# A change to a kernel

A Trainium2 kernel in raw Bass. Each change is traced through the code before it is run; then its result is given, and at the end why.

## The kernel

This version passes the check below. Parts that the changes do not touch are left out, as marked.

~~~python
from contextlib import ExitStack
import numpy as np
import concourse.bass as bass
from concourse import mybir
P = 128
F32 = mybir.dt.float32
F32R = mybir.dt.float32r
BF16 = mybir.dt.bfloat16
U32 = mybir.dt.uint32
I32 = mybir.dt.int32
ALU = mybir.AluOpType
ACT = mybir.ActivationFunctionType
AX = mybir.AxisListType
MIX = 0.6
EPS = 1e-5
def build(nc, x, ctx, g_xattn, g_ffn, mix_w, mix_b, wg, W, bias, out):
    B, S, H = x.shape
    D = ctx.shape[2]
    E = W.shape[0]
    N = B * S
    T = N // P
    K = H // P
    DC = D // P
    TB = S // P
    GR = 4
    NG = T // GR
    assert (K, TB, DC, E) == (8, 8, 2, 8) and T % GR == 0
    ROW = H + 16
    TOK, SQ, TH, MEAN, VAR, LG = H, H + 1, H + 2, H + 3, H + 4, H + 8
    RX = 16
    RTH = 4
    LEAD = 6
    Q, NB, QW = 4, 4, H // 4
    RING = 3
    TURN = 2 * RING
    SLOTS = -(-(2 * (E - 1) + N // P) // TURN) * TURN
    TAB = SLOTS + TURN
    HALVES = 2 * E
    HALF = H // 2
    NOBODY = 2 * N
    WR = 4
# ... lines 42 to 44 left out
    table = nc.dram_tensor("table", [E * N, ROW], F32, kind="Internal").ap()
    sj_row = nc.dram_tensor("sj_row", [B, S], F32, kind="Internal").ap()
    SCORED_BEHIND = {0: (2, 0, 2), 1: (2, 2, 4), 2: (3, 0, 2), 3: (3, 2, 4), 4: (4, 0, 2), 5: (4, 2, 3), 6: (4, 3, 4),
# ... lines 48 to 50 left out
    with st:
        def sb(name, shape, dt=F32, where=st):
            return where.enter_context(nc.sbuf_tensor(name, shape, dt))
        def sem(name):
            return st.enter_context(nc.semaphore(name))
# ... lines 56 to 59 left out
        gates = sb("gates", [P, 3])
# ... lines 61 to 68 left out
        wcol = sb("wcol", [P, 2 * DC])
        wj_bc = sb("wj_bc", [P, DC, P])
        wg_sb = sb("wg_sb", [P, K, E])
        si_half = sb("si_half", [P, T])
        sj_col = sb("sj_col", [P, T])
# ... lines 74 to 112 left out
        with zone:
            even_weights = sb("even_weights", [P, 2, K, H], F32, zone)
            xr = sb("xr", [P, RX, ROW], F32, zone)
            th = sb("th", [P, RTH, H], F32, zone)
            ctx_in = sb("ctx_in", [P, 2, GR * D], F32, zone)
            ctx_tr = sb("ctx_tr", [P, GR, DC, P], F32, zone)
            sj = sb("sj", [P, 2, P, TB], F32, zone)
            xc_tr = sb("xc_tr", [P, 2, K, P], F32, zone)
            zone_end = nc.sbuf_base
        w_row = even_weights[:, 0, 0, 0:2 * D]
        all_products = even_weights[:, :, :, :].rearrange("p a k o -> p (a k o)")[:, 2 * D:]
        lower_f, ones = th[:, RTH - 1, 0:P], th[:, RTH - 2, 0:P]
        after_start, start_by_slot = [ctx_tr[:, :, :, :].rearrange("p c d n -> p (c d n)")[:, TAB * E * j:TAB * E * (j + 1)]
                                      .rearrange("p (s e) -> p s e", e=E) for j in range(2)]
        sj_flat = sj[:, 0, :, :].rearrange("p n c -> p (n c)")
        end_by_slot = sj_flat[:, 0:TAB * E].rearrange("p (s e) -> p s e", e=E)
        n_begun, newest, nth, base, not_last, used, kinds = [
            sj_flat[:, TAB * (E + j):TAB * (E + j + 1)] for j in range(7)]
        wt = sb("wt", [P, 4, 2, K, HALF], F32R)
        rows = sb("rows", [P, RING, ROW])
        xb = sb("xb", [P, 2, NB, QW])
# ... lines 134 to 137 left out
        pair = [st.enter_context(nc.psum_tensor(f"pair{i}", [P, 2 * HALF], F32)) for i in range(4)]
        xt_ps, out_ps = pair[0:2], pair[0:2]
        cut_a, cut_b = pair[2], pair[3]
        lgt_ps, small = pair[3][0:E, 0:HALF].rearrange("e (r n) -> e r n", r=GR), pair[3][:, HALF:2 * HALF]
        lg_ps = small[:, 0:GR * E].rearrange("p (r e) -> p r e", e=E)
        rank_ps = small[:, 64:64 + GR * E].rearrange("p (r e) -> p r e", e=E)
        tot_ps = pair[3][:, 0:E]
        lgt = bias_bc[0:E, 1, 0:HALF].rearrange("e (r n) -> e r n", r=GR)
        gates_landed = sem("gates_landed")
        wcol_landed = sem("wcol_landed")
        w_row_landed = sem("w_row_landed")
        wg_landed = sem("wg_landed")
        bias_landed = sem("bias_landed")
# ... lines 151 to 160 left out
        dve_passed = sem("dve_passed")
        act_passed = sem("act_passed")
        ones_ready = sem("ones_ready")
        masks_ready = sem("masks_ready")
        tanh_ready = sem("tanh_ready")
        scales_ready = sem("scales_ready")
        wj_ready = sem("wj_ready")
        ctx_turned = sem("ctx_turned")
        ctx_copied = sem("ctx_copied")
        sj_summed = sem("sj_summed")
        sj_col_ready = sem("sj_col_ready")
        sj_stored = sem("sj_stored")
        sj_landed = sem("sj_landed")
        ln_b_ready = sem("ln_b_ready")
        sj_ready = sem("sj_ready")
        si_ready = sem("si_ready")
        raw_ready = sem("raw_ready")
        mv_ready = sem("mv_ready")
        tok_ready = sem("tok_ready")
        th_ready = sem("th_ready")
        lin_ready = sem("lin_ready")
        xc_ready = sem("xc_ready")
        sq_ready = sem("sq_ready")
        xc_turned = sem("xc_turned")
        xc_copied = sem("xc_copied")
        routed = sem("routed")
        lgt_copied = sem("lgt_copied")
        by_token = sem("by_token")
        hot_ready = sem("hot_ready")
        ranked = sem("ranked")
        pos_ready = sem("pos_ready")
# ... lines 192 to 204 left out
        rec_ready = sem("rec_ready")
        mean_part = sem("mean_part")
        gate_part = sem("gate_part")
        gate_ready = sem("gate_ready")
        rb_ready = sem("rb_ready")
        base_ready = sem("base_ready")
        summed = sem("summed")
        finished = sem("finished")
        block = st.enter_context(nc.Block())
        def ctx_home(g):
            return pair[(2, 0)[g]]
        def ctx_turned_home(g):
            return xc_tr[:, 1, :, :].rearrange("p (c d) n -> p c d n", c=GR) if g else ctx_tr[:, :, :, :]
        def sj_sum(g):
            return ctx_home(g)[:, 0:HALF].rearrange("p (c n) -> p c n", c=GR)
        def slot_of(t):
            return t % RX
        def tile_of(rows_of, t):
            return rows_of[t // TB, t % TB]
        def group_of(rows_of, g):
            return rows_of[g // 2, g % 2]
        def in_blocks(rows_of, q):
            return rows_of[:, QW * q:QW * (q + 1)].rearrange("(b i) c -> i b c", b=NB)
        def blocked(tile):
            return tile.rearrange("p b (k j) -> p k b j", j=32)
        def turned(ps):
            return ps[:, :].rearrange("p (k b i) -> p k b i", k=K, b=NB)
        def load_blocks(engine, row0, u):
            for q in (0, 2, 1, 3):
                engine.dma_start(xb[32 * q:32 * (q + 1), u % 2, :, :],
                                 in_blocks(table[bass.ds(row0, P), :], q)).then_inc(xb_landed[u % 2], 16)
        def load_rows(engine, row0, u, place):
            engine.dma_start(rows[:, bass.ds(place, 1), :].rearrange("p a h -> p (a h)"),
                             table[bass.ds(row0, P), :]).then_inc(rows_landed[u % 2], 16)
        @block.sync
        def _(sp):
            for g in range(2):
                sp.dma_start(ctx_in[:, g, :], group_of(ctx_t, g)).then_inc(ctx_landed[g], 16)
            for t in range(4):
                sp.dma_start(xr[:, t, 0:H], tile_of(x_t, t)).then_inc(x_landed[t], 16)
            def load_context(g):
                if g < 4:
                    sp.wait_ge(ctx_turned, g - 1)
                sp.wait_ge(si_ready, g - 1)
                sp.dma_start(ctx_in[:, g % 2, :], group_of(ctx_t, g)).then_inc(ctx_landed[g % 2], 16)
            def spread_scores(b):
                sp.wait_ge(sj_col_ready, 2 * b)
                sp.dma_start(sj_row[b:b + 1, :].rearrange("a (p c) -> (a p) c", c=TB),
                             sj_col[:, TB * b:TB * (b + 1)]).then_inc(sj_stored, 16)
                sp.wait_ge(sj_stored, 16 * b)
                if b > 1:
                    sp.wait_ge(th_ready, TB * (b - 1))
                sp.dma_start(sj[:, b % 2, :, :].rearrange("p n c -> p (n c)"),
                             sj_row[b:b + 1, :].to_broadcast([P, S])).then_inc(sj_landed, 16)
            sp.dma_start(wg_sb[:, :, :], wg.rearrange("(k p) e -> p k e", p=P)).then_inc(wg_landed, 16)
            for t in range(4, 6):
                sp.dma_start(xr[:, t, 0:H], tile_of(x_t, t)).then_inc(x_landed[t], 16)
            for g in (2, 3):
                load_context(g)
# ... lines 264 to 271 left out
            def load_piece(e, m):
                for q in (0, 2, 1, 3):
                    sp.dma_start(w_raw[32 * q:32 * (q + 1), m % WR, :, :],
                                 in_blocks(W[e, P * m:P * (m + 1), :], q)).then_inc(w_landed[m % WR], 16)
            def load_piece_of(n, m):
                w_rows = W.rearrange("e o h -> (e o) h")
                for q in (0, 2, 1, 3):
                    sp.dma_start(w_raw[32 * q:32 * (q + 1), m, :, :],
                                 in_blocks(w_rows[bass.ds(HALF * n + P * m, P), :], q)).then_inc(w_landed[m], 16)
            for t in range(RX, T):
                if t in (18, 20):
# ... lines 283 to 299 left out
            def row_of(t):
                return sp.value_load(slot_tab[0:1, 2, t:t + 1], min_val=0, max_val=E * N - P)
            load_blocks(sp, row_of(1), 1)
            load_rows(sp, row_of(1), 1, 1)
# ... lines 304 to 339 left out
        def _(pool):
            steps = [0]
            def link(ins):
                steps[0] += 1
                ins.then_inc(pool_step, 1)
                pool.wait_ge(pool_step, steps[0])
            def settled(done, value):
                pool.wait_ge(done, value)
                pool.sem_inc(pool_passed, 1)
# ... lines 349 to 373 left out
            def of_group(g, col):
                s = slot_of(GR * g)
                return xr[:, s:s + GR, col:col + 1].rearrange("p r a -> p (r a)")
            def norm_some(t0, n):
                s, some = slot_of(t0), slice(t0, t0 + n)
                def of_some(col):
                    return xr[:, s:s + n, col:col + 1].rearrange("p r a -> p (r a)")
                pool.wait_ge(mv_ready, t0 + n)
                link(nc.gpsimd.tensor_scalar(ln_v[:, 0:n], of_some(VAR), EPS, None, ALU.add))
                link(nc.gpsimd.tensor_tensor(ln_r[:, 0:n], ln_v[:, 0:n], minus_half[:, 0:n], ALU.pow))
                link(nc.gpsimd.tensor_scalar(ln_na[:, 0:n], ln_r[:, 0:n], nc_ln[:, 0:1], -1.0, ALU.mult, ALU.add))
                link(nc.gpsimd.tensor_tensor(ln_ma[:, some], of_some(MEAN), ln_na[:, 0:n], ALU.mult))
                link(nc.gpsimd.tensor_scalar(ln_a[:, some], ln_r[:, 0:n], c_ln[:, 0:1], 1.0, ALU.mult, ALU.add))
            def tokens(g):
                nc.gpsimd.iota(of_group(g, TOK).bitcast(I32), [[1, GR]],
                               base=S * (g // 2) + GR * (g % 2), channel_multiplier=TB).then_inc(tok_ready, 1)
            def norm_scalars(g):
                norm_some(GR * g, GR)
                tokens(g)
            def shift(t):
                pool.wait_ge(th_ready, t + 1)
                nc.gpsimd.tensor_scalar(ln_b[:, t:t + 1], xr[:, slot_of(t), TH:TH + 1], nc2h[:, 0:1],
                                        ln_ma[:, t:t + 1], ALU.mult, ALU.add).then_inc(ln_b_ready, 1)
            def linear(t):
                s = slot_of(t)
                pool.wait_ge(ln_b_ready, t + 1)
                nc.gpsimd.tensor_scalar(xr[:, s, 0:H], xr[:, s, 0:H], ln_a[:, t:t + 1], ln_b[:, t:t + 1],
                                        ALU.mult, ALU.add).then_inc(lin_ready, 1)
            def store(t):
                s = slot_of(t)
                pool.wait_ge(pos_ready, t // GR + 1)
                pool.wait_ge(tok_ready, t // GR + 1)
                pool.wait_ge(sq_ready, t + 1)
                nc.gpsimd.indirect_dma_start(
                    out=table, out_offset=bass.IndirectOffsetOnAxis(ap=pos[:, t:t + 1], axis=0),
                    in_=xr[:, s, :], in_offset=None,
                    bounds_check=E * N - 1, oob_is_err=False).then_inc(row_stored[s], 16)
# ... lines 411 to 430 left out
            def slot_scalars(u, n, k, k2):
                settled(rows_landed[k2], 16 * n + 16)
                nc.gpsimd.tensor_scalar(scal[:, k, 0:1], rows[:, k, SQ:SQ + 1], 1.0 / H, EPS,
                                        ALU.mult, ALU.add).then_inc(var_ready, 1)
                nc.gpsimd.tensor_scalar(scal[:, k, 1:2], rows[:, k, TH:TH + 1], c2h[:, 0:1], c2[:, 0:1],
                                        ALU.mult, ALU.add).then_inc(mean_part, 1)
                settled(var_ready, u + 1)
                nc.gpsimd.tensor_tensor(scal[:, k, 2:3], scal[:, k, 0:1], minus_half[:, 0:1],
                                        ALU.pow).then_inc(rstd_ready, 1)
                settled(mean_part, u + 1)
                nc.gpsimd.tensor_tensor(scal[:, k, 3:4], scal[:, k, 1:2], rows[:, k, MEAN:MEAN + 1], ALU.add)
                settled(esum_ready, u + 1)
                nc.gpsimd.tensor_tensor(scal[:, k, 5:6], scal[:, k, 4:5], minus_one[:, :], ALU.pow).then_inc(rec_ready, 1)
# ... lines 444 to 448 left out
                settled(rb_ready, u + 1)
                nc.gpsimd.tensor_tensor(rows[:, k, 0:H], rows[:, k, 0:H], rb[:, :], ALU.add).then_inc(base_ready, 1)
            slot_scalars(0, 0, 0, 0)
            pool.wait_ge(slots_told, 1)
            pool.wait_ge(limits_told, 1)
            def slot(t, r, i):
                slot_scalars(t + 1, RING * i + (r + 1) // 2, (r + 1) % RING, (r + 1) % 2)
                if r > 1:
                    settled(out_stored[r % 2], 16 * RING * i + 16 * (r // 2))
                else:
                    with pool.If(i > 0):
                        settled(out_stored[r % 2], 16 * RING * i)
# ... lines 461 to 463 left out
                nc.gpsimd.indirect_dma_start(
                    out=out_rows,
                    out_offset=bass.IndirectOffsetOnAxis(ap=scatter_row[:, r % RING:r % RING + 1], axis=0),
                    in_=rows[:, r % RING, 0:H], in_offset=None,
                    bounds_check=N - 1, oob_is_err=False).then_inc(out_stored[r % 2], 16)
            with pool.Fori(0, SLOTS // TURN) as i:
# ... lines 470 to 487 left out
            for k in range(2):
                pool.wait_ge(xb_landed[k], 64 * ((filled + (4 - k)) // 2))
        @block.scalar
        def _(act):
            def settled(done, value):
                act.wait_ge(done, value)
                act.sem_inc(act_passed, 1)
            def context_copy(g):
                act.wait_ge(ctx_turned, g + 1)
                nc.scalar.activation(ctx_turned_home(g).rearrange("p c d n -> p (c d n)"), ctx_home(g)[:, :],
                                     ACT.Copy).then_inc(ctx_copied, 1)
            def first_scores(g):
                act.wait_ge(sj_summed, g + 1)
                nc.scalar.activation(sj[:, 0, :, GR * g:GR * (g + 1)].rearrange("p n c -> p c n"),
                                     sj_sum(g), ACT.Identity, bias=gates[:, 2:3]).then_inc(sj_ready, 1)
            def half_tanh(t):
                b = t // TB
                if b:
                    act.wait_ge(sj_landed, 16 * b)
                else:
                    act.wait_ge(sj_ready, 2)
                act.wait_ge(si_ready, t // GR + 1)
                act.wait_ge(mv_ready, t + 1)
                if t >= RTH:
                    act.wait_ge(xc_ready, t - RTH + 1)
                    act.wait_ge(sq_ready, t - RTH + 1)
                nc.scalar.activation(th[:, t % RTH, :], sj[:, b % 2, :, :].rearrange("p n c -> p (n c)"),
                                     ACT.Tanh, bias=si_half[:, t:t + 1], scale=0.5,
                                     accum_out=xr[:, slot_of(t), TH:TH + 1]).then_inc(th_ready, 1)
            def square(t):
                act.wait_ge(xc_ready, t + 1)
                nc.scalar.activation(th[:, t % RTH, :], xr[:, slot_of(t), 0:H], ACT.Square,
                                     accum_out=xr[:, slot_of(t), SQ:SQ + 1]).then_inc(sq_ready, 1)
            def copy_turned(t):
                act.wait_ge(xc_turned, t + 1)
                if t >= 2:
                    act.wait_ge(routed, t - 1)
                nc.scalar.activation(xc_tr[:, t % 2, :, :].rearrange("p k n -> p (k n)"), xt_ps[t % 2][:, :],
                                     ACT.Copy).then_inc(xc_copied, 1)
            def logits_copy(g):
                act.wait_ge(routed, GR * (g + 1))
                if g:
                    act.wait_ge(by_token, g)
                nc.scalar.activation(lgt, lgt_ps, ACT.Copy).then_inc(lgt_copied, 1)
            with nc.allow_non_contiguous_dma(reason="512 weights, once, as columns"):
                act.dma_start(wcol[:, :], mix_w.rearrange("a (c p) -> p (a c)", p=P)).then_inc(wcol_landed, 16)
            act.dma_start(gates[:, 0:1], g_xattn.unsqueeze(0).to_broadcast([P, 1])).then_inc(gates_landed, 16)
            act.dma_start(gates[:, 1:2], g_ffn.unsqueeze(0).to_broadcast([P, 1])).then_inc(gates_landed, 16)
            act.dma_start(gates[:, 2:3], mix_b.unsqueeze(0).to_broadcast([P, 1])).then_inc(gates_landed, 16)
            act.dma_start(w_row, mix_w.to_broadcast([P, 2 * D])).then_inc(w_row_landed, 16)
            for g in range(2):
                context_copy(g)
            act.wait_ge(gates_landed, 48)
            nc.scalar.activation(th2[:, :], gates[:, 0:2], ACT.Tanh).then_inc(tanh_ready, 1)
            for g in range(2):
                first_scores(g)
            for t in range(RTH - 1):
                half_tanh(t)
            for t in range(T):
                g, r = t // GR, t % GR
                if r == 1 and g > 0:
                    logits_copy(g - 1)
                if t:
                    square(t - 1)
                copy_turned(t)
                if t + RTH - 1 < T:
                    half_tanh(t + RTH - 1)
            square(T - 1)
            logits_copy(NG - 1)
            def cut_high(n, m, place, ps):
                act.wait_ge(w_turned, WR * n + m + 1)
                nc.scalar.activation(
                    wt[:, bass.ds(place, 1), 0, :, P * m:P * (m + 1)].rearrange("p a k o -> p (a k) o"),
                    ps[:, :].rearrange("p (k o) -> p k o", k=K), ACT.Copy).then_inc(w_hi_ready, 1)
            def xt_high(u, k, ps):
                act.wait_ge(xb_turned, u + 1)
                nc.scalar.activation(xt[:, bass.ds(k, 1), 0, :, :].rearrange("p a k n -> p (a k n)"), ps[:, :],
                                     ACT.Copy).then_inc(xt_hi_ready, 1)
            def scalar_of(k, j):
                return scal[:, bass.ds(k, 1), j:j + 1].rearrange("p a b -> p (a b)")
            def exp_sum(u, k):
                settled(rstd_ready, u + 1)
                nc.scalar.activation(ez[:, :], rows[:, bass.ds(k, 1), LG:LG + E].rearrange("p a e -> p (a e)"), ACT.Exp,
                                     scale=scalar_of(k, 2), accum_out=scalar_of(k, 4)).then_inc(esum_ready, 1)
            def scaled_bias(u, k, e, par):
                settled(bias_landed, 16 * e + 16)
                settled(gate_ready, u + 1)
                if not isinstance(u, int):
                    settled(base_ready, u)
                nc.scalar.activation(rb[:, :], bias_bc[:, bass.ds(par, 1), :].rearrange("p a h -> p (a h)"),
                                     ACT.Identity, bias=scalar_of(k, 3), scale=scalar_of(k, 6)).then_inc(rb_ready, 1)
            for m in range(4):
                cut_high(0, m, 0, (cut_a, pair[1])[m % 2])
# ... lines 581 to 589 left out
            with act.Fori(0, SLOTS // TURN) as i:
                for r in range(TURN):
                    t = TURN * i + r
                    def table_of(j, u, top):
                        return act.value_load(slot_tab[0:1, j, bass.ds(u, 1)], min_val=0, max_val=top)
                    work = table_of(0, t, 3)
                    with act.If(work > 0):
# ... lines 597 to 610 left out
                        if r == 0:
                            with act.If(i > 0):
                                settled(out_stored[1], 16 * RING * i)
                            with act.Else():
                                act.nop()
                        else:
                            settled(out_stored[(r - 1) % 2], 16 * RING * i + 16 * ((r - 1) // 2) + 16)
                        load_rows(act, table_of(2, t + 2, E * N - P), r, behind)
# ... lines 619 to 621 left out
        def _(dve):
            steps = [0]
            def link(ins):
                steps[0] += 1
                ins.then_inc(dve_step, 1)
                dve.wait_ge(dve_step, steps[0])
            def mark(ins):
                steps[0] += 1
                ins.then_inc(dve_step, 1)
                return steps[0]
            def after(step):
                dve.wait_ge(dve_step, step)
            def settled(done, value):
                dve.wait_ge(done, value)
                dve.sem_inc(dve_passed, 1)
            dve.wait_ge(wcol_landed, 16)
            for c in range(DC):
                last = nc.vector.tensor_copy(wj_bc[:, c, :], wcol[:, DC + c:DC + c + 1].to_broadcast([P, P]))
            last.then_inc(wj_ready, 1)
            def products_at(n):
                return all_products[:, D * n:D * (n + 1)]
            def score(g, c0, c1):
                dve.wait_ge(ctx_landed[g % 2], 16 * (g // 2 + 1))
                for c in range(c0, c1):
                    ctx_of = ctx_in[:, g % 2, D * c:D * (c + 1)]
                    t = GR * g + c
                    last = nc.vector.scalar_tensor_tensor(
                        out=products_at(t), in0=ctx_of, scalar=0.5, in1=w_row[:, 0:D],
                        op0=ALU.mult, op1=ALU.mult, accum_out=si_half[:, t:t + 1])
                    if g > 1:
                        last = nc.vector.scalar_tensor_tensor(
                            out=products_at(T + t - TB), in0=ctx_of, scalar=1.0, in1=w_row[:, D:2 * D],
                            op0=ALU.mult, op1=ALU.mult, accum_out=sj_col[:, t:t + 1])
                if c1 < GR:
                    return
                if g > 1:
                    link(last)
                    nc.vector.tensor_scalar(sj_col[:, GR * g:GR * (g + 1)], sj_col[:, GR * g:GR * (g + 1)],
                                            gates[:, 2:3], None, ALU.add).then_inc(sj_col_ready, 1)
                    dve.sem_inc(si_ready, 1)
                else:
                    last.then_inc(si_ready, 1)
            def stats(t):
                s = slot_of(t)
                dve.wait_ge(x_landed[s], 16 * (t // RX + 1))
                for h in range(2):
                    last = nc.vector.bn_stats(raw[:, t % 2, h, :], xr[:, s, HALF * h:HALF * (h + 1)])
                last.then_inc(raw_ready, 1)
            def moments(t):
                dve.wait_ge(raw_ready, t + 1)
                nc.vector.bn_aggr(xr[:, slot_of(t), MEAN:MEAN + 2],
                                  raw[:, t % 2, :, :].rearrange("p a b -> p (a b)")).then_inc(mv_ready, 1)
            def add_tanh(t):
                s = slot_of(t)
                dve.wait_ge(lin_ready, t + 1)
                nc.vector.scalar_tensor_tensor(out=xr[:, s, 0:H], in0=th[:, t % RTH, :], scalar=c2[:, 0:1],
                                               in1=xr[:, s, 0:H], op0=ALU.mult, op1=ALU.add).then_inc(xc_ready, 1)
            def per_expert(ap):
                return ap.unsqueeze(2).to_broadcast([P, GR, E])
            def choose(g):
                s, lg = slot_of(GR * g), lg_ps
                dve.wait_ge(by_token, g + 1)
                link(nc.vector.reduce_max(top[:, :], lg, AX.X))
                link(nc.vector.tensor_tensor(pick[:, :, :], lg, per_expert(top[:, :]), ALU.is_equal))
                link(nc.vector.tensor_tensor(pick[:, :, :], pick[:, :, :],
                                             iota_pick[:, :].unsqueeze(1).to_broadcast([P, GR, E]), ALU.mult))
                link(nc.vector.reduce_max(top_pick[:, :], pick[:, :, :], AX.X))
                nc.vector.tensor_tensor(xr[:, s:s + GR, LG:LG + E], lg, per_expert(top[:, :]), ALU.subtract)
                nc.vector.tensor_tensor(onehot[:, g % 2, :, :], pick[:, :, :], per_expert(top_pick[:, :]),
                                        ALU.is_equal).then_inc(hot_ready, 1)
            def position(g):
                hot = onehot[:, g % 2, :, :]
                dve.wait_ge(hot_ready, g + 1)
                link(nc.vector.reduce_sum(hot_sum[:, :], hot.rearrange("p r e -> p e r"), AX.X))
                dve.wait_ge(cum_ready, g + 1)
                nc.vector.tensor_tensor(cum[:, (g + 1) % 2, :], cum[:, g % 2, :], hot_sum[:, :],
                                        ALU.add).then_inc(cum_ready, 1)
                dve.wait_ge(ranked, g + 1)
                link(nc.vector.tensor_tensor(place[:, :, :], rank_ps, hot, ALU.mult))
                with nc.allow_low_precision("whole numbers below 2**15"):
                    nc.vector.reduce_sum(pos[:, GR * g:GR * (g + 1)], place[:, :, :], AX.X).then_inc(pos_ready, 1)
            dve.wait_ge(w_row_landed, 16)
            score(0, 0, GR)
            for t in range(2):
                stats(t)
                moments(t)
            dve.wait_ge(tanh_ready, 1)
            nc.vector.tensor_scalar(c2[:, :], th2[:, 0:1], MIX / 2, None, ALU.mult)
            nc.vector.tensor_scalar(c_ln[:, :], th2[:, 0:1], 1.0 - MIX, None, ALU.mult)
            nc.vector.tensor_scalar(nc_ln[:, :], th2[:, 0:1], MIX - 1.0, None, ALU.mult)
            nc.vector.tensor_scalar(nc2h[:, :], th2[:, 0:1], -MIX / 2 / H, None, ALU.mult)
            nc.vector.tensor_scalar(c2h[:, :], th2[:, 0:1], MIX / 2 / H, None, ALU.mult).then_inc(scales_ready, 1)
            score(1, 0, GR)
            for t in range(2, LEAD):
                stats(t)
                moments(t)
            for t in range(T):
                g, r = t // GR, t % GR
                add_tanh(t)
                if t + LEAD < T:
                    stats(t + LEAD)
                if r == 2 and g > 0:
                    position(g - 1)
                if t + LEAD < T:
                    moments(t + LEAD)
                if r == 1 and g > 0:
                    choose(g - 1)
                if t in SCORED_BEHIND:
                    score(*SCORED_BEHIND[t])
            def turn_weights(n, m, ps):
                if m > 1:
                    dve.wait_ge(w_ready, WR * n + m - 1)
                dve.wait_ge(w_landed[m], 64 * n + 64)
                nc.vector.transpose(turned(ps), blocked(w_raw[:, m, :, :])).then_inc(w_turned, 1)
            def cut_low(n, m, place, ps):
                dve.wait_ge(w_hi_ready, WR * n + m + 1)
                where = wt[:, bass.ds(place, 1), :, :, P * m:P * (m + 1)]
                nc.vector.tensor_tensor(where[:, :, 1].rearrange("p a k o -> p (a k) o"),
                                        ps[:, :].rearrange("p (k o) -> p k o", k=K),
                                        where[:, :, 0].rearrange("p a k o -> p (a k) o").bitcast(F32),
                                        ALU.subtract).then_inc(w_ready, 1)
            def turn_rows(u, n, k, ps):
                dve.wait_ge(xb_landed[k], 64 * n + 64)
                nc.vector.transpose(turned(ps), blocked(xb[:, k, :, :])).then_inc(xb_turned, 1)
            def xt_low(u, k, ps):
                dve.wait_ge(xt_hi_ready, u + 1)
                where = xt[:, bass.ds(k, 1), :, :, :]
                nc.vector.tensor_tensor(where[:, :, 1].rearrange("p a k n -> p (a k n)"), ps[:, :],
                                        where[:, :, 0].rearrange("p a k n -> p (a k n)").bitcast(F32),
                                        ALU.subtract).then_inc(xt_ready, 1)
            def finish(t, r, k):
                settled(base_ready, t + 1)
                mine = rows[:, bass.ds(k, 1), :]
                nc.vector.tensor_scalar(scatter_row[:, bass.ds(k, 1)], mine[:, :, TOK:TOK + 1]
                                        .rearrange("p a b -> p (a b)").bitcast(I32),
                                        beyond[:, bass.ds(t, 1)], None, ALU.max)
                settled(summed, t + 2)
                row_of = mine[:, :, 0:H].rearrange("p a h -> p (a h)")
                nc.vector.scalar_tensor_tensor(out=row_of, in0=out_ps[r % 2][:, :],
                                               scalar=scal[:, bass.ds(k, 1), 7:8].rearrange("p a b -> p (a b)"),
                                               in1=row_of, op0=ALU.mult, op1=ALU.add).then_inc(finished, 1)
            turn_weights(0, 0, cut_a)
            dve.wait_ge(xc_copied, T)
# ... lines 765 to 768 left out
            position(NG - 1)
            dve.sem_inc(finished, 2)
            turn_weights(0, 2, cut_a)
            turn_weights(0, 3, pair[1])
# ... lines 773 to 775 left out
            def per_slot(ap):
                return ap.unsqueeze(1).to_broadcast([P, TAB, E])
            link(nc.vector.scalar_tensor_tensor(out=cnt[:, :], in0=tot_ps, scalar=float(P - 1), in1=ebase[:, :],
                                                op0=ALU.add, op1=ALU.subtract))
            nc.vector.tensor_copy(total[:, :], tot_ps)
            link(nc.vector.tensor_scalar(n_slots_i[:, :], cnt[:, :], 7, None, ALU.arith_shift_right))
            link(nc.vector.tensor_scalar(n_slots[:, :], n_slots_i[:, :], 2.0, None, ALU.max))
            link(nc.vector.tensor_tensor_scan(slot_end[:, :], eight_ones[:, :], n_slots[:, :], 0.0, ALU.mult, ALU.add))
            link(nc.vector.tensor_tensor(slot_start[:, :], slot_end[:, :], n_slots[:, :], ALU.subtract))
            link(nc.vector.tensor_tensor(after_start, slots_all, per_slot(slot_start[:, :]), ALU.is_ge))
# ... lines 786 to 790 left out
            after(begun)
            nc.vector.tensor_scalar(slot_tab[:, 1, :], n_begun[:, :], -1.0, None, ALU.add)
            nc.vector.tensor_scalar(not_last[:, :], n_begun[:, :], float(E), None, ALU.is_lt)
            nc.vector.tensor_scalar(base[:, :], n_begun[:, :], float(N), float(-N), ALU.mult, ALU.add)
            after(starts)
            link(nc.vector.reduce_max(newest[:, :], start_by_slot, AX.X))
# ... lines 797 to 805 left out
            nc.vector.tensor_scalar(n_filled[:, :], slot_end[:, E - 1:E], 1.0, None, ALU.mult)
            link(nc.vector.tensor_scalar(used[:, :], iota_slot[:, :], slot_end[:, E - 1:E], None, ALU.is_lt))
            link(nc.vector.scalar_tensor_tensor(out=not_last[:, :], in0=nth[:, :], scalar=0.0, in1=not_last[:, :],
                                                op0=ALU.is_equal, op1=ALU.mult))
            with nc.allow_low_precision("whole numbers"):
                nc.vector.reduce_sum(in_place[:, :], used[:, :].rearrange("p (a s) -> p s a", s=2), AX.X)
            link(nc.vector.tensor_tensor(kinds[:, :], not_last[:, :], used[:, :], ALU.add))
            nc.vector.tensor_copy(slot_tab[:, 0, 0:1], kinds[:, 0:1])
            link(nc.vector.scalar_tensor_tensor(out=slot_tab[:, 0, 1:TAB], in0=not_last[:, 0:TAB - 1], scalar=2.0,
                                                in1=kinds[:, 1:TAB], op0=ALU.mult, op1=ALU.add))
            nc.vector.scalar_tensor_tensor(out=slot_tab[:, 3, :], in0=slot_tab[:, 1, :], scalar=2.0,
                                           in1=slot_tab[:, 0, :], op0=ALU.mult, op1=ALU.add).then_inc(slots_told, 1)
            cut_low(0, 3, 0, pair[1])
            dve.wait_ge(w_ready, WR - 1)
# ... lines 820 to 839 left out
            with dve.Fori(0, SLOTS // TURN) as i:
                for r in range(TURN):
                    t = TURN * i + r
                    def rows_cut(behind, t=t):
                        xt_low(t + 2, behind, cut_a)
                        dve.wait_ge(xt_ready, t + 3)
                    work = dve.value_load(slot_tab[0:1, 0, bass.ds(t, 1)], min_val=0, max_val=3)
                    with dve.If(work > 0):
# ... lines 848 to 850 left out
                        with dve.If(work > 1):
                            n = dve.value_load(slot_tab[0:1, 3, bass.ds(t, 1)], min_val=0, max_val=HALVES - 1)
                            home = dve.snap(n % 4)
                            for m in range(WR):
                                turn_weights(n, m, (cut_b, cut_a)[m % 2])
                                if m == 0:
                                    rows_cut(behind)
                                else:
                                    cut_low(n, m - 1, home, (cut_b, cut_a)[(m - 1) % 2])
                            cut_low(n, WR - 1, home, cut_a)
# ... lines 861 to 864 left out
                    with dve.Else():
                        dve.nop()
        @block.tensor
        def _(pe):
            pe.wait_ge(ones_ready, 1)
            for n in range(8):
                nc.tensor.matmul(pair[1][:, 0:P], ones, ones, start=True, stop=True)
            pe.wait_ge(masks_ready, 1)
            def turn_context(g):
                pe.wait_ge(ctx_landed[g], 16)
                for c in range(GR):
                    for d in range(DC):
                        n = DC * c + d
                        last = nc.tensor.transpose(ctx_home(g)[:, P * n:P * (n + 1)],
                                                   ctx_in[:, g, P * n:P * (n + 1)], ident[:, :])
                last.then_inc(ctx_turned, 1)
            def sum_rows(g):
                pe.wait_ge(ctx_copied, g + 1)
                for d in range(DC):
                    last = nc.tensor.matmul(sj_sum(g), wj_bc[:, d, :], ctx_turned_home(g)[:, :, d, :],
                                            start=(d == 0), stop=(d == DC - 1))
                last.then_inc(sj_summed, 1)
            def turn_tile(t):
                pe.wait_ge(xc_ready, t + 1)
                if t >= 2:
                    pe.wait_ge(xc_copied, t - 1)
                for k in range(K):
                    last = nc.tensor.transpose(xt_ps[t % 2][:, P * k:P * (k + 1)],
                                               xr[:, slot_of(t), P * k:P * (k + 1)], ident[:, :])
                last.then_inc(xc_turned, 1)
            def route(t):
                pe.wait_ge(xc_copied, t + 1)
                g, r = t // GR, t % GR
                if r == 0 and g > 0:
                    pe.wait_ge(lgt_copied, g)
                for k in range(K):
                    last = nc.tensor.matmul(lgt_ps[:, r, :], wg_sb[:, k, :], xc_tr[:, t % 2, k, :],
                                            start=(k == 0), stop=(k == K - 1))
                last.then_inc(routed, 1)
            def logits_by_token(g):
                pe.wait_ge(lgt_copied, g + 1)
                if g:
                    pe.wait_ge(pos_ready, g)
                for r in range(GR):
                    last = nc.tensor.matmul(lg_ps[:, r, :], lgt[:, r, :], ident[0:E, 0:E], start=True, stop=True)
                last.then_inc(by_token, 1)
            def rank(g):
                pe.wait_ge(hot_ready, g + 1)
                pe.wait_ge(cum_ready, g + 1)
                nc.tensor.matmul(rank_ps, ones_bf[:, :],
                                 cum[:, g % 2, :].unsqueeze(1).to_broadcast([P, GR, E]), start=True, stop=False)
                for r in range(GR - 1):
                    nc.tensor.matmul(rank_ps[:, r + 1:GR, :], ones_bf[:, :],
                                     onehot[:, g % 2, r, :].unsqueeze(1).to_broadcast([P, GR - 1 - r, E]),
                                     start=False, stop=False)
                nc.tensor.matmul(rank_ps, lower_bf[:, :], onehot[:, g % 2, :, :],
                                 start=False, stop=True).then_inc(ranked, 1)
            for g in range(2):
                turn_context(g)
            pe.wait_ge(wcol_landed, 16)
            pe.wait_ge(wj_ready, 1)
            for g in range(2):
                sum_rows(g)
            for n in range(24):
                nc.tensor.matmul(pair[3][:, 0:HALF], ones_bf[:, :],
                                 lower_bf[:, :].unsqueeze(1).to_broadcast([P, GR, P]), start=True, stop=True)
            pe.wait_ge(wg_landed, 16)
            pe.wait_ge(sj_ready, 2)
            for t in range(T):
                g, r = t // GR, t % GR
                turn_tile(t)
                if r == 1 and g > 0:
                    logits_by_token(g - 1)
                if r == 2 and g > 0:
                    rank(g - 1)
                if t:
                    route(t - 1)
            route(T - 1)
            logits_by_token(NG - 1)
            rank(NG - 1)
            pe.wait_ge(cum_ready, NG + 1)
            nc.tensor.matmul(tot_ps, ones_bf[:, :], cum[:, NG % 2, :], start=True, stop=True).then_inc(totalled, 1)
            for n in range(60):
                nc.tensor.matmul(pair[0][:, 0:HALF], ones_bf[:, :],
                                 lower_bf[:, :].unsqueeze(1).to_broadcast([P, GR, P]), start=True, stop=True)
            def multiply(t, r, e, place):
                pe.wait_ge(xt_ready, t + 1)
                pe.wait_ge(finished, t + 1)
                for h in range(2):
                    pe.wait_ge(w_ready, K * e + WR * (h + 1))
                    for k in range(K):
                        for n, (x_part, w_part) in enumerate(((0, 0), (0, 1), (1, 0))):
                            last = nc.tensor.matmul(
                                out_ps[r % 2][:, HALF * h:HALF * (h + 1)], xt[:, r % RING, x_part, k, :],
                                wt[:, bass.ds(place + h, 1), w_part, k, :].rearrange("p a o -> p (a o)"),
                                start=(k == 0 and n == 0), stop=(k == K - 1 and n == 2))
                last.then_inc(summed, 1)
            pe.sem_inc(summed, 1)
            pe.wait_ge(slots_told, 1)
            with pe.Fori(0, SLOTS // TURN) as i:
                for r in range(TURN):
                    t = TURN * i + r
                    work = pe.value_load(slot_tab[0:1, 0, bass.ds(t, 1)], min_val=0, max_val=3)
                    with pe.If(work > 0):
                        e = pe.value_load(slot_tab[0:1, 1, bass.ds(t, 1)], min_val=0, max_val=E - 1)
                        multiply(t, r, e, pe.snap(2 * (e % 2)))
                    with pe.Else():
                        pe.nop()
def kernel(**inputs):
    import concourse.bacc as bacc
# ... lines 975 to 978 left out
    for name in names:
        a = np.ascontiguousarray(inputs[name])
        arrays[f"in_{name}"] = a
        args.append(nc.dram_tensor(f"in_{name}", a.shape, mybir.dt.from_np(a.dtype), kind="ExternalInput").ap())
    shape = inputs["x"].shape
    args.append(nc.dram_tensor("out_x", shape, F32, kind="ExternalOutput").ap())
    build(nc, *args)
    r = run_bass_kernel_spmd(nc, [arrays], core_ids=[0])
    return r.results[0]["out_x"]
~~~

## The check

Each version is built for the chip and then run in the instruction-level simulator with its race detector on. The run must end, and the outputs must be finite and agree with the reference within bounds. A version can fail by a data race, a semaphore race, a deadlock, NaN or inf, wrong values, a read of memory that it has not written, or a refusal by the build. The simulator fills memory that was never written with NaN and refuses most reads of bytes that still belong to an earlier tile.

## Change 1, to the kernel above

~~~diff
--- before.py
+++ after.py
@@ -173,6 +173,8 @@
         sj_landed = sem("sj_landed")
         ln_b_ready = sem("ln_b_ready")
         sj_ready = sem("sj_ready")
+        si_summed = sem("si_summed")
+        scored = sem("scored")
         si_ready = sem("si_ready")
         raw_ready = sem("raw_ready")
         mv_ready = sem("mv_ready")
@@ -217,6 +219,8 @@
             return xc_tr[:, 1, :, :].rearrange("p (c d) n -> p c d n", c=GR) if g else ctx_tr[:, :, :, :]
         def sj_sum(g):
             return ctx_home(g)[:, 0:HALF].rearrange("p (c n) -> p c n", c=GR)
+        def col_sum(g):
+            return ctx_home(g)[:, HALF + P:HALF + P + 2 * GR].rearrange("p (c a) -> p c a", a=2)
         def slot_of(t):
             return t % RX
         def tile_of(rows_of, t):
@@ -245,7 +249,8 @@
             def load_context(g):
                 if g < 4:
                     sp.wait_ge(ctx_turned, g - 1)
-                sp.wait_ge(si_ready, g - 1)
+                if g > 3:
+                    sp.wait_ge(scored, g - 3)
                 sp.dma_start(ctx_in[:, g % 2, :], group_of(ctx_t, g)).then_inc(ctx_landed[g % 2], 16)
             def spread_scores(b):
                 sp.wait_ge(sj_col_ready, 2 * b)
@@ -500,13 +505,20 @@
                 act.wait_ge(sj_summed, g + 1)
                 nc.scalar.activation(sj[:, 0, :, GR * g:GR * (g + 1)].rearrange("p n c -> p c n"),
                                      sj_sum(g), ACT.Identity, bias=gates[:, 2:3]).then_inc(sj_ready, 1)
+            def score_columns(g):
+                act.wait_ge(si_summed, g + 1)
+                nc.scalar.activation(si_half[:, GR * g:GR * (g + 1)], col_sum(g)[:, :, 0:1].rearrange("p c a -> p (c a)"),
+                                     ACT.Copy, scale=0.5).then_inc(si_ready, 1)
             def half_tanh(t):
                 b = t // TB
                 if b:
                     act.wait_ge(sj_landed, 16 * b)
                 else:
                     act.wait_ge(sj_ready, 2)
-                act.wait_ge(si_ready, t // GR + 1)
+                if t < TB:
+                    act.wait_ge(si_ready, t // GR + 1)
+                else:
+                    act.wait_ge(scored, t // GR - 1)
                 act.wait_ge(mv_ready, t + 1)
                 if t >= RTH:
                     act.wait_ge(xc_ready, t - RTH + 1)
@@ -522,6 +534,8 @@
                 act.wait_ge(xc_turned, t + 1)
                 if t >= 2:
                     act.wait_ge(routed, t - 1)
+                elif t == 1:
+                    act.wait_ge(si_summed, 2)
                 nc.scalar.activation(xc_tr[:, t % 2, :, :].rearrange("p k n -> p (k n)"), xt_ps[t % 2][:, :],
                                      ACT.Copy).then_inc(xc_copied, 1)
             def logits_copy(g):
@@ -541,7 +555,10 @@
             nc.scalar.activation(th2[:, :], gates[:, 0:2], ACT.Tanh).then_inc(tanh_ready, 1)
             for g in range(2):
                 first_scores(g)
-            for t in range(RTH - 1):
+            score_columns(0)
+            half_tanh(0)
+            score_columns(1)
+            for t in range(1, RTH - 1):
                 half_tanh(t)
             for t in range(T):
                 g, r = t // GR, t % GR
@@ -639,28 +656,24 @@
                 last = nc.vector.tensor_copy(wj_bc[:, c, :], wcol[:, DC + c:DC + c + 1].to_broadcast([P, P]))
             last.then_inc(wj_ready, 1)
             def products_at(n):
-                return all_products[:, D * n:D * (n + 1)]
+                return all_products[:, D * (n - 2 * TB):D * (n - 2 * TB + 1)]
             def score(g, c0, c1):
                 dve.wait_ge(ctx_landed[g % 2], 16 * (g // 2 + 1))
                 for c in range(c0, c1):
                     ctx_of = ctx_in[:, g % 2, D * c:D * (c + 1)]
                     t = GR * g + c
+                    nc.vector.scalar_tensor_tensor(
+                        out=products_at(2 * t), in0=ctx_of, scalar=0.5, in1=w_row[:, 0:D],
+                        op0=ALU.mult, op1=ALU.mult, accum_out=si_half[:, t:t + 1])
                     last = nc.vector.scalar_tensor_tensor(
-                        out=products_at(t), in0=ctx_of, scalar=0.5, in1=w_row[:, 0:D],
-                        op0=ALU.mult, op1=ALU.mult, accum_out=si_half[:, t:t + 1])
-                    if g > 1:
-                        last = nc.vector.scalar_tensor_tensor(
-                            out=products_at(T + t - TB), in0=ctx_of, scalar=1.0, in1=w_row[:, D:2 * D],
-                            op0=ALU.mult, op1=ALU.mult, accum_out=sj_col[:, t:t + 1])
+                        out=products_at(2 * t + 1), in0=ctx_of, scalar=1.0, in1=w_row[:, D:2 * D],
+                        op0=ALU.mult, op1=ALU.mult, accum_out=sj_col[:, t:t + 1])
                 if c1 < GR:
                     return
-                if g > 1:
-                    link(last)
-                    nc.vector.tensor_scalar(sj_col[:, GR * g:GR * (g + 1)], sj_col[:, GR * g:GR * (g + 1)],
-                                            gates[:, 2:3], None, ALU.add).then_inc(sj_col_ready, 1)
-                    dve.sem_inc(si_ready, 1)
-                else:
-                    last.then_inc(si_ready, 1)
+                last.then_inc(scored, 1)
+                dve.wait_ge(scored, g - 1)
+                nc.vector.tensor_scalar(sj_col[:, GR * g:GR * (g + 1)], sj_col[:, GR * g:GR * (g + 1)],
+                                        gates[:, 2:3], None, ALU.add).then_inc(sj_col_ready, 1)
             def stats(t):
                 s = slot_of(t)
                 dve.wait_ge(x_landed[s], 16 * (t // RX + 1))
@@ -700,8 +713,6 @@
                 link(nc.vector.tensor_tensor(place[:, :, :], rank_ps, hot, ALU.mult))
                 with nc.allow_low_precision("whole numbers below 2**15"):
                     nc.vector.reduce_sum(pos[:, GR * g:GR * (g + 1)], place[:, :, :], AX.X).then_inc(pos_ready, 1)
-            dve.wait_ge(w_row_landed, 16)
-            score(0, 0, GR)
             for t in range(2):
                 stats(t)
                 moments(t)
@@ -711,10 +722,10 @@
             nc.vector.tensor_scalar(nc_ln[:, :], th2[:, 0:1], MIX - 1.0, None, ALU.mult)
             nc.vector.tensor_scalar(nc2h[:, :], th2[:, 0:1], -MIX / 2 / H, None, ALU.mult)
             nc.vector.tensor_scalar(c2h[:, :], th2[:, 0:1], MIX / 2 / H, None, ALU.mult).then_inc(scales_ready, 1)
-            score(1, 0, GR)
             for t in range(2, LEAD):
                 stats(t)
                 moments(t)
+            dve.wait_ge(w_row_landed, 16)
             for t in range(T):
                 g, r = t // GR, t % GR
                 add_tanh(t)
@@ -884,6 +895,14 @@
                     last = nc.tensor.matmul(sj_sum(g), wj_bc[:, d, :], ctx_turned_home(g)[:, :, d, :],
                                             start=(d == 0), stop=(d == DC - 1))
                 last.then_inc(sj_summed, 1)
+            def sum_columns(g):
+                pe.wait_ge(ctx_copied, g + 1)
+                for c in range(GR):
+                    for d in range(DC):
+                        last = nc.tensor.matmul(col_sum(g)[:, c, :], ctx_turned_home(g)[:, c, d, :],
+                                                wcol[:, :].rearrange("p (a d) -> p a d", d=DC)[:, :, d],
+                                                start=(d == 0), stop=(d == DC - 1))
+                last.then_inc(si_summed, 1)
             def turn_tile(t):
                 pe.wait_ge(xc_ready, t + 1)
                 if t >= 2:
@@ -925,11 +944,14 @@
             pe.wait_ge(wj_ready, 1)
             for g in range(2):
                 sum_rows(g)
+            for g in range(2):
+                sum_columns(g)
             for n in range(24):
                 nc.tensor.matmul(pair[3][:, 0:HALF], ones_bf[:, :],
                                  lower_bf[:, :].unsqueeze(1).to_broadcast([P, GR, P]), start=True, stop=True)
             pe.wait_ge(wg_landed, 16)
             pe.wait_ge(sj_ready, 2)
+            pe.wait_ge(si_ready, 2)
             for t in range(T):
                 g, r = t // GR, t % GR
                 turn_tile(t)
~~~

### Trace

1. The hunks, in order.
 - Two semaphores are added, `si_summed` and `scored`.
 - `col_sum(g)` is a view of `ctx_home(g)`, columns 640 to 647 (HALF = 512, P = 128), shaped [P, 4, 2].
 - `load_context` loses its `si_ready` wait and gains `scored >= g - 3` for g > 3.
 - `score_columns(g)` on ScalarE writes `si_half[:, 4g:4g+4]` and increments `si_ready`.
 - `half_tanh` waits on `si_ready` for t < 8 and on `scored` from t = 8.
 - `copy_turned(1)` gains `si_summed >= 2`.
 - The first tanhs are interleaved with `score_columns`.
 - `products_at` is renumbered; `score` serves only g >= 2 and increments `scored`.
 - `score(0)` and `score(1)` are removed, and the `w_row_landed` wait moves down.
 - `sum_columns(g)` is added on TensorE, with its calls and a wait `si_ready >= 2` before tile 0.

2. Banks of `col_sum`. Each pair is 1024 fp32, two 2 KiB banks, and four pairs fill the eight. Columns 640..647 lie wholly in the second bank, while `sj_sum` takes columns 0..511, the first. Can ScalarE's `first_scores` collide with TensorE's `sum_columns` in the same pair? They use different banks, which the Trainium skill's PSUM page measures as clean. The other earlier reader, `context_copy(g)`, covers both banks; `pe.wait_ge(ctx_copied, g + 1)` orders it before the new write.

3. Accumulation. For g = 0, c = 0: d = 0 has `start=True`, d = 1 accumulates, then c = 1 starts. Does that start, which clears bits across the whole bank, spoil c = 0? The PSUM page says only bits are cleared, not data, and c = 0 has already had its second matmul. The groups run one after another, never interleaved, so all eight columns keep their sums.

4. Operands and values. `lhsT` is `ctx_turned_home(g)[:, c, d, :]`, [128, 128], with feature index on partitions and tokens free; the transpose loop's `n = DC * c + d` matches that layout. `rhs` is `wcol` viewed "p (a d)" at fixed d: columns d and 2 + d, fp32 [128, 2] with step 2. `wcol` column 2a + d holds the weights of half a, and `wj_bc` already takes DC + c as the second half. The output is [128 tokens, 2]; index 0 is the first-half product. The removed DVE code made 0.5 times that; now `ACT.Copy, scale=0.5` does. The bias stays in `sj` through `first_scores`, so tanh's input is unchanged. Operands are fp32, the result goes to PSUM, and ScalarE reads PSUM and writes SBUF: legal. `wcol` has arrived by `pe.wait_ge(wcol_landed, 16)`, which precedes the calls.

5. Who overwrites the sources of `sum_columns`? For g = 1 the source is `xc_tr[:, 1]`, first overwritten by `copy_turned(1)`; the new `act.wait_ge(si_summed, 2)` stops that. `copy_turned(0)` writes half 0, untouched here. `ctx_tr` (g = 0) is next written by the slot tables, after the whole token loop, which TensorE enters only after these sums.

6. Who overwrites the result? `col_sum(1)` sits in pair[0], which is `xt_ps[0]`; `turn_tile(0)` writes columns 0..1023 of it. Without protection this would race with `score_columns(1)`. TensorE now holds at `pe.wait_ge(si_ready, 2)` before the loop, and only the two `score_columns` increment `si_ready`, both on ScalarE in order. `col_sum(0)` is in pair[2], next written as `cut_a` by `turn_weights(0, 0, cut_a)` after DVE's last `add_tanh`, which follows `th_ready` increments issued later on ScalarE's strict FIFO than the read.

7. Is there a startup cycle? ScalarE's order is `first_scores(0)`, `first_scores(1)`, `score_columns(0)`, `half_tanh(0)`, `score_columns(1)`. `half_tanh(0)` needs `sj_ready` 2, `si_ready` 1 and `mv_ready` 1. `mv_ready` comes from DVE's `moments(0)`, before DVE waits on `tanh_ready`, and needs only the x load. `si_summed` 1 and 2 come from TensorE, which waits only for `ctx_copied` there; ScalarE gave both earlier. The 24 warm-up matmuls go to pair[3]. TensorE's wait for `si_ready` 2 therefore depends on nothing TensorE has yet to do. No cycle.

8. Context buffers. `load_context(2)` overwrites `ctx_in[:, 0]` after `ctx_turned >= 1`, and g = 3 after 2. With `score(0)` and `score(1)` removed, TensorE's transpose is the only reader of groups 0 and 1, so the dropped wait has no reader left to guard. Group 4 overwrites group 2's home and waits `scored >= 1`; group 7 waits 4, meaning group 5 is scored. TensorE does not read these. Each `ctx_landed` count still reaches its waiter before another load on that semaphore is issued: group 0's 16 is awaited by TensorE, group 2's 32 by DVE in `score`.

9. Counts of `scored`. Group 2's last chunk (2, 2, 4) at t = 1 makes it 1; DVE's own `dve.wait_ge(scored, g - 1)` asks 1, for g = 7 it asks 6. `half_tanh(8)` asks 8 // 4 - 1 = 1, `half_tanh(31)` asks 6, if T is 32 (the drawn shape is not printed). Does the increment on the final sj op also cover `si_half`'s accumulators, issued before it? VectorE is strict FIFO per the TensorE page, and the waiter sees completion of the later instruction. The bias add reads `sj_col` only after that same wait, replacing `link(last)`. `sj_col_ready` still steps once per group, so `spread_scores(b)` meets 2b.

10. Scratch. `products_at(2t)` at t = 8 gives index 0; at t = 31 the second is 47. `all_products` is 16384 - 512 = 15872 columns, 62 slots of 256. In bounds and written only. `w_row` is read first by `score(2, 0, 2)` at t = 0, after the moved `w_row_landed` wait. `gates` for the bias add is covered by `tanh_ready`, raised after ScalarE's `gates_landed` 48.

11. DVE neighbours of the removed blocks: `stats(2)` now follows the scalar constants directly and writes `raw[:, 0]`, whose reader `moments(0)` was issued before `stats(1)`; `moments(1)` waits for the `raw_ready` increment of `stats(1)`, which covers that read. `moments(5)` is followed by `add_tanh(0)`, which waits for `lin_ready`.

12. Lines left out of the sync and pool blocks could wait on `si_ready` above 2, which would hang; nothing printed does, and both printed users were converted. They are not guessed at.

13. Forecast: every traced place closes. The riskiest new access is `score_columns(1)` reading pair[0] just before `turn_tile(0)` reuses it, closed by `pe.wait_ge(si_ready, 2)`; next is `xc_tr[:, 1]`, closed by `act.wait_ge(si_summed, 2)`. The version is expected to pass.

Verdict before the run: it passes the check (chance of passing: 87 in 100).

### Result

The version passed the check. It also gave the right result on a Trainium2 chip.

## Why change 1 passed

A near version failed with a data race:

~~~text
PsumBankConflict: PSUM bank conflict (core 0): PE WRITE(pair0) and the earlier Activation READ(pair0) both use PSUM bank 1, partitions 0-31, and nothing orders them: the earlier instruction is Activation instruction #13 and engine PE is only synchronized with Activation instructions through #12.
Prior Instruction I-1705 : ACT Activation wait:S[si_summed]>=2 out=[dt.float32@si_half_set+4:[[32, 128], [1, 4]]] in=[dt.float32@pair0_set+640:[[1024, 128], [2, 4]], 0, 0.5, 0] func=ActivationFunctionType.Copy  update:S[si_ready]++1
[cut]
~~~

From that version to this one:

~~~diff
--- before.py
+++ after.py
@@ -952,4 +952,5 @@
             pe.wait_ge(wg_landed, 16)
             pe.wait_ge(sj_ready, 2)
+            pe.wait_ge(si_ready, 2)
             for t in range(T):
                 g, r = t // GR, t % GR
~~~

The easiest place to break is pair[0]. `ctx_home(1)` is `pair[0]`, so `col_sum(1)` occupies columns 640 to 647, in its second bank; `xt_ps[0]` is the same tensor, and `turn_tile(0)` writes all 1024 of its columns. `turn_tile(0)` itself waits for `xc_ready`, which leads back to `half_tanh(0)`. On ScalarE that is issued just before `score_columns(1)`, so the chain says nothing of the later read. `pe.wait_ge(si_ready, 2)` ahead of the token loop closes the gap, since the second `si_ready` increment is on that very read.

The near version lacks only this line. Its message names the read: ACT with `wait:S[si_summed]>=2`, in `pair0_set+640`, out `si_half_set+4`, which is `score_columns(1)`. TensorE is synchronized through Activation #12 and the read is #13. Counting the five DMAs first, #12 is `half_tanh(0)`. The writing instruction is cut; likely it is one of the transposes of `turn_tile(0)` with k from 4 to 7.

The deciding rule is in the message and in the Trainium skill's PSUM page: two engines must not use one bank and quadrant at once, so a semaphore must order them. The passing version gave the right result on the chip; the near version there is not run.

The trace in hindsight. The forecast was right, and step 6 decided it: it named the same read, the same overwriting tile and the wait that the near version lacks.

Step 7 has one false phrase: `moments(0)` "needs only the x load". VectorE first passes `dve.wait_ge(wcol_landed, 16)`, so the `wcol` load is needed as well; no cycle follows.

Step 5 credits the new wait in `copy_turned(1)`, but `score_columns(1)`, earlier on ScalarE, already waits for `si_summed` 2, so that line is redundant.

Step 9 assumed T is 32. Step 12 left unseen `si_ready` waits open; the pass settles that none hangs.

To carry over. When a new result is placed in a PSUM bank that a later loop reuses, check that the writer waits, directly or through a chain, on the new read itself or on a later compute instruction or explicit drain of the reading engine; a chain through an earlier instruction of the reading engine does not cover it.
